# A change to a kernel

A Trainium2 kernel in raw Bass. Each change is traced through the code before it is run; then its result is given, and at the end why.

## The inputs

From the reference program:

~~~python
kernel_name = 'mk_flamingo_gated_d1_seqx_r4_d19e44'
~~~

The reference program's inputs, by name, type and shape:

~~~text
x: float32 [4, 512, 256]
ctx_768: float32 [4, 1024, 192]
g_xattn: float32 [1]
g_ffn: float32 [1]
L0_xattn_Wq: float32 [256, 256]
L0_xattn_bq: float32 [256]
L0_xattn_Wk: float32 [192, 256]
L0_xattn_bk: float32 [256]
L0_xattn_Wv: float32 [192, 256]
L0_xattn_bv: float32 [256]
L0_xattn_Wo: float32 [256, 256]
L0_xattn_bo: float32 [256]
L0_ffn_norm_weight: float32 [256]
L0_ffn_router_w: float32 [8, 256]
L0_ffn_sw1: float32 [256, 1024]
L0_ffn_sb1: float32 [1024]
L0_ffn_sw2: float32 [1024, 256]
L0_ffn_sb2: float32 [256]
L0_ffn_ew1: float32 [8, 256, 1024]
L0_ffn_eb1: float32 [8, 1024]
L0_ffn_ew2: float32 [8, 1024, 256]
L0_ffn_eb2: float32 [8, 256]
~~~

## The kernel

This version passes the check below. Parts that the changes do not touch are left out, as marked.

~~~python
from contextlib import ExitStack
import concourse.bass as bass
from concourse import mybir
ALU = mybir.AluOpType
ACT = mybir.ActivationFunctionType
AX = mybir.AxisListType
F32 = mybir.dt.float32
F32R = mybir.dt.float32r
BF16 = mybir.dt.bfloat16
I32 = mybir.dt.int32
U32 = mybir.dt.uint32
P = 128
# ... lines 13 to 19 left out
def flamingo_block(nc, x, ctx_kv, g_xattn, g_ffn, wq, bq, wk, bk, wv, bv, wo, bo,
                   norm_w, router_w, sw1, sb1, sw2, sb2, ew1, eb1, ew2, eb2, out):
    B, NQ, D = x.shape
    _, NK, CK = ctx_kv.shape
    E, _, H = ew1.shape
    HEADS, DH, BLK = 16, 16, 32
    PH = P // DH
# ... lines 27 to 30 left out
    KD = D // P
    CT = CK - P
    HM = H // P
    GROUPS = HEADS // 4
    CHUNK = 2 * P
# ... lines 36 to 38 left out
    LISTED = HALF + SLOTS
    CAP = B * NQ + CHUNK
    S, F, HF = "shared", "routed, two tiles of tokens", "routed, one tile of tokens"
# ... lines 42 to 46 left out
        kind, c = CHUNKS[i]
# ... lines 48 to 53 left out
        kind, j = ROUTED[s - 1]
# ... lines 55 to 61 left out
    DEEP = 7
    W_K, W_V, W_Q, W_O = range(4)
# ... lines 64 to 75 left out
    with ExitStack() as top:
        def sem(name):
            return top.enter_context(nc.semaphore(name))
        def sb(name, shape, dt=F32, scope=top):
# ... lines 80 to 82 left out
        wo_p = [sb(f"wo_p{i}", [P, KD, D], F32R) for i in range(2)]
        ident = sb("ident", [P, P])
        before = sb("before", [P, P])
        ones = sb("ones", [P, P])
        bo_bc = sb("bo_bc", [P, D])
        tanh_g = sb("tanh_g", [P, 2])
        g_bc = sb("g_bc", [P, 2])
        rw_t = sb("rw_t", [P, KD, E])
        bv_col = sb("bv_col", [P, KD])
# ... lines 92 to 106 left out
        one = ExitStack()
        raw = ExitStack()
        w_raw = sb("w_raw", [P, 4, 512], F32, raw)
# ... lines 110 to 119 left out
        bias_rows = sb("bias_rows", [P, P], F32, rows)
# ... lines 121 to 124 left out
        wq_p = [sb(f"wq_p{i}", [P, KD, D], F32R, qkv) for i in range(2)]
        wk_p = [sb(f"wk_p{i}", [P, 2, D], F32R, qkv) for i in range(2)]
        wv_p = [sb(f"wv_p{i}", [P, 2, D], F32R, qkv) for i in range(2)]
# ... lines 128 to 188 left out
        two = ExitStack()
        raw_0 = [sb(f"w{i}_raw0", [P, 2048], F32, two) for i in (1, 2)]
        h_p0 = [sb(f"h_p0{j}", [P, HM, CHUNK], F32R, two) for j in range(2)]
        w2_p01 = sb("w2_p01", [P, HM, D], F32R, two)
        h_p10 = sb("h_p10", [P, HM, CHUNK], F32R, two)
        xt_p0 = [sb(f"xt_p0{j}", [P, KD, CHUNK], F32R, two) for j in range(2)]
        w1_p0 = [sb(f"w1_p0{j}", [P, KD, H], F32R, two) for j in range(2)]
        w2_p00 = sb("w2_p00", [P, HM, D], F32R, two)
        h_p11 = sb("h_p11", [P, HM, CHUNK], F32R, two)
# ... lines 198 to 202 left out
        set_0 = dict(raw=raw_0, w1=w1_p0, w2=w2_p0)
        b1_sb = [sb(f"b1_sb{i}", [P, HM], F32, two) for i in range(3)]
# ... lines 205 to 220 left out
        set_1 = dict(raw=[sb(f"w{i}_raw1", [P, 2048], F32, two) for i in (1, 2)],
                     w1=[sb(f"w1_p1{j}", [P, KD, H], F32R, two) for j in range(2)],
                     w2=[sb(f"w2_p1{j}", [P, HM, D], F32R, two) for j in range(2)])
        sb("beside_after", [P, 320], F32, two)
        raw_2 = sb("w1_raw2", [P, 2048], F32, two)
        w1_raw = [raw[:, :].rearrange("p (k h) -> p k h", k=KD) for raw in (set_0["raw"][0], set_1["raw"][0], raw_2)]
        w2_raw = [w["raw"][1][:, :].rearrange("p (k d) -> p k d", k=HM) for w in (set_0, set_1)]
# ... lines 228 to 230 left out
        pv = top.enter_context(nc.psum_tensor("pv", [P, 512], F32))
        mb = top.enter_context(nc.psum_tensor("mb", [P, 512], F32))
        loaded_x = [sem(f"loaded_x{n}") for n in range(B)]
        loaded_w = [sem(f"loaded_w{i}") for i in range(3)]
        loaded_wo = sem("loaded_wo")
        loaded_bias = sem("loaded_bias")
# ... lines 237 to 242 stand in the diff
        max_done = sem("max_done")
        consts_set = sem("consts_set")
        sums_set = sem("sums_set")
        sums_done = sem("sums_done")
        w_split = sem("w_split")
        tanh_done = sem("tanh_done")
        dve_step = sem("dve_step")
        pool_step = sem("pool_step")
# ... lines 251 to 328 left out
        TX, TC, Q, K, V = range(5)
        PREP = []
        for n in range(B):
            PREP += [(n, TC, i) for i in range(4)]
            if n == 0:
                PREP += [(n, K, i) for i in range(4)] + [(n, V, i) for i in range(4)]
                continue
            if n == 1:
                PREP += [(0, TX, 0), (0, TX, 1), (1, K, 0), (1, K, 1), (0, Q, 0), (0, Q, 1)]
            else:
                PREP += [(n - 1, Q, 0), (n - 1, Q, 1), (n, K, 0), (n, K, 1)]
            if n < B - 1:
                PREP += [(n, K, 2), (n, K, 3), (n, V, 0), (n, V, 1), (n, TX, 0), (n, V, 2), (n, TX, 1), (n, V, 3)]
            else:
                PREP += [(n, TX, 0), (n, TX, 1), (n, K, 2), (n, K, 3), (n, Q, 0), (n, Q, 1),
                         (n, V, 0), (n, V, 1), (n, V, 2), (n, V, 3)]
        FILLS = len(PREP)
        STATS_AT = ((0, K, 0), (1, K, 0), (1, V, 2), (2, V, 0))
        STAGED = [(n, kind, j) for n, kind, j in PREP if kind in (Q, K)]
        STAGES = len(STAGED)
        BY_ACT = (TX, TC, Q, K)
# ... lines 350 to 356 stand in the diff
            return sum(not act_alone(k) for k in range(f + 1))
        def at(n, kind, j):
            return PREP.index((n, kind, j))
# ... lines 360 to 368 left out
        bias_bank = pv[:, :]
        WO, TN, LOGITS, PLACES = range(4)
        POST = ((WO, 0), (WO, 1), (TN, 0), (TN, 1), (LOGITS, 0), (PLACES, 0))
        NORM_BEFORE = POST.index((TN, 0))
# ... lines 373 to 392 left out
        def result_of(i, t):
            if i == len(CHUNKS) - 1 and t == 1:
                return hbank(HM // 2 * i)[:, 0:D]
            return result_bank(i)[:, t * D:(t + 1) * D]
        def mb_count(what):
            return (B - 1) * len(POST) + MB.index(what) + 1
# ... lines 399 to 401 left out
        def post_slot(b, s):
            return POST_AT.index(s) if b > 0 and s in POST_AT else None
        def after(n, kind, t):
            i = POST.index((kind, t))
            return n * len(POST) + i + 1 if n < B - 1 else mb_count((n, i))
        CHECKS = B * HEADS + 1 + KD
        STEPS = ("h0 h1 h2 h3 r0 r1 r2 r3".split(), "h0 h1 r0 h2 r1 h3 r2 r3".split())
# ... lines 409 to 420 left out
        def _(sp):
            def load(dst, src, done):
                sp.dma_start(dst, src).then_inc(done, 16)
            load(ctx_raw[0][:, :, 0:CK], ctx_t[0], loaded_ctx[0])
            for i, w in ((W_K, wk), (W_V, wv)):
                load(w_raw[:, i, 0:D], w[0:P, :], loaded_w[i])
                for rows in (slice(0, CT), slice(CT, 2 * CT)):
                    load(w_raw[rows, i, D:2 * D], w[P:CK, :], loaded_w[i])
                if i == W_K:
                    load(x_sb[:, 0:QT, :], x_t[0], loaded_x[0])
            load(w_raw[:, W_Q, :].rearrange("p (k n) -> p k n", k=KD), wq.rearrange("(k p) n -> p k n", p=P), loaded_w[W_Q])
            load(ctx_raw[1][:, :, 0:CK], ctx_t[1], loaded_ctx[1])
            for n in range(1, B):
                load(x_sb[:, n * QT:(n + 1) * QT, :], x_t[n], loaded_x[n])
            wo_rows = wo.rearrange("(a k g i d) n -> g i a d k n", a=2, k=KD, g=2, i=2)
            for j in range(4):
# ... lines 437 to 442 stand in the diff
                rows, first = (q_rows, q_first) if kind == Q else (k_rows, k_first)
                cols = slice(half * 512, half * 512 + 512)
                for part in range(2):
                    if part == 0:
# ... lines 447 to 449 left out
                    src = stage_p[s % DEEP][part][:, :].bitcast(F32)
                    if n:
                        sp.dma_start(rows[n, part, m * P:(m + 1) * P, cols], src).then_inc(stage_out[s % DEEP], 16)
                        continue
                    for blk, parts in enumerate(PASSES):
                        if parts[kind == Q] == part:
                            sp.dma_start(first[m, blk].rearrange("d q n -> (d q) n")[:, cols],
                                         src).then_inc(stage_out[s % DEEP], 16)
            def stack_loads(n, h, done):
# ... lines 459 to 464 left out
                return [(stack[64 * a + DH * blk:64 * a + DH * blk + DH, pairs, :].bitcast(F32),
                         rows[n, part].rearrange("(a d pair) n -> a d pair n", a=2, d=DH)[a, :, pairs, :], done)
                        for blk, parts in enumerate(((0, 0), (0, 1), (1, 0))) for a in range(2)
                        for rows, stack, part in ((k_rows, k_stack, parts[0]), (q_rows, q_stack, parts[1]))]
            def load_stacks(n, h, done):
                for dst, src, done in stack_loads(n, h, done):
                    load(dst, src, done)
            def next_stacks(n, h):
                sp.wait_ge(scores_done, 2 * KT * ((n - 1) * GROUPS + 2 * h + 2))
                load_stacks(n, h, stack_in[h])
            written = STAGED.index((0, Q, KD - 1)) + 1
            first = stack_loads(0, 0, stack_in[0]) + stack_loads(0, 1, stack_in[1])
# ... lines 477 to 483 stand in the diff
                    for _ in range(min(3, len(first))):
                        load(*first.pop(0))
            for one_load in first:
                load(*one_load)
# ... lines 488 to 490 left out
            load(nw_bc[:, :], norm_w.rearrange("(a n) -> a n", a=1).to_broadcast([P, D]), loaded_nw)
# ... lines 492 to 538 left out
            def load_biases(s):
# ... lines 540 to 544 left out
                if s >= 3:
                    sp.wait_ge(relu_done, relus(HM // 2 * last_of(s - 3) + HM // 2 - 1))
                    sp.wait_ge(y_read, last_of(s - 3) + 1)
                sp.dma_start(b1_sb[s % 3][:, :], c1).then_inc(biases_in[s % 3], 16)
                sp.dma_start(b2_sb[s % 3][:, :], c2.to_broadcast([P, D])).then_inc(biases_in[s % 3], 16)
            def load_slot(j):
                at, tiles = listed(j + 1), tiles_of(AHEAD + j)
                row = sp.value_load(slot_row[0:1, at:at + 1], min_val=0, max_val=E * CAP - CHUNK)
# ... lines 553 to 564 left out
            for e in range(E):
                row = sp.value_load(pad_row[0:1, e:e + 1], min_val=0, max_val=E * CAP - CHUNK)
# ... lines 567 to 592 left out
            with sp.If(used > FULL):
                sp.wait_ge(y_read, len(CHUNKS))
                for k in range(LATE):
# ... lines 596 to 599 left out
                    row = sp.value_load(slot_row[0:1, j:j + 1], min_val=0, max_val=E * CAP - CHUNK)
                    load(w1_raw[0], ew1[bass.ds(e, 1)].rearrange("e d h -> (e d) h").rearrange("(k p) h -> p k h", p=P), late_in)
                    load(w2_raw[0], ew2[bass.ds(e, 1)].rearrange("e h d -> (e h) d").rearrange("(k p) d -> p k d", p=P), late_in)
                    load(b1_sb[0][:, :], b1_cols[1:E + 1][bass.ds(e, 1)].rearrange("e p m -> (e p) m"), late_in)
                    load(b2_sb[0][:, :], eb2[bass.ds(e, 1), :].to_broadcast([P, D]), late_in)
                    load(x_in[0][:, :, :], slot_x[bass.ds(row, CHUNK), :].rearrange("(t p) d -> p t d", p=P), late_in)
                sp.wait_ge(late_out, 32 * LATE)
                sp.wait_ge(combined, T)
                for c in range(2):
                    load(y_all[c][:, :, :], y_late[c * B * NQ:(c + 1) * B * NQ].rearrange("(t p) d -> p t d", p=P), late_back)
                for t in range(T):
                    sp.wait_ge(late_combined, t + 1)
                    load(out_t[t // QT, t % QT], x_sb[:, t, :], stored)
# ... lines 613 to 622 left out
        def _(pool):
            count = [0]
            def step(ins):
                count[0] += 1
                ins.then_inc(pool_step, 1)
                pool.wait_ge(pool_step, count[0])
            def rsqrt(which, src, eps):
                step(nc.gpsimd.tensor_scalar(ra[:, :], src, eps, None, ALU.add))
                step(nc.gpsimd.tensor_tensor(rs[:, which, :], ra[:, :], half_neg[:, :], ALU.pow))
                step(nc.gpsimd.tensor_tensor(rt[:, :], rs[:, which, :], rs[:, which, :], ALU.mult))
                step(nc.gpsimd.tensor_tensor(rt[:, :], rt[:, :], ra[:, :], ALU.mult))
                step(nc.gpsimd.tensor_scalar(rt[:, :], rt[:, :], -0.5, 1.5, ALU.mult, ALU.add))
                return nc.gpsimd.tensor_tensor(rs[:, which, :], rs[:, which, :], rt[:, :], ALU.mult)
            rounds = [0]
            def wait_stats():
                rounds[0] += 1
                pool.wait_ge(stats_done, rounds[0])
# ... lines 640 to 645 stand in the diff
                    last = nc.gpsimd.tensor_scalar(normed[:, n * QT + t, 0:D], x_sb[:, n * QT + t, :], mv[:, 0, t, 0:1],
                                                   rs[:, 0, t:t + 1], ALU.subtract, ALU.mult)
                    if t < tiles - 1:
                        step(last)
                last.then_inc(xn_done, 1)
            def norm_mlp(n):
                wait_stats()
                var = mv[:, 1, :, 1]
                step(nc.gpsimd.tensor_scalar(ms[:, :], var, LN_EPS, RMS_EPS, ALU.add, ALU.mult))
                step(nc.gpsimd.tensor_tensor(ms[:, :], ms[:, :], var, ALU.add))
                rsqrt(1, ms[:, :], 0.0).then_inc(rstd_done, 1)
                pool.wait_ge(rstd_done, rounds[0])
            step(nc.gpsimd.memset(ident[:, :], 0.0))
            nc.gpsimd.affine_select(out=ident[:, :], in_=ident[:, :], compare_op=ALU.not_equal,
# ... lines 660 to 669 stand in the diff
                nc.gpsimd.tensor_copy(raw[:, :, CK:2 * P], raw[:, :, P:CK]).then_inc(ctx_twice, 1)
            twice(0)
            step(nc.gpsimd.memset(zero_t[:, :], 0.0))
            step(nc.gpsimd.memset(before[:, :], 1.0))
# ... lines 674 to 677 left out
                                allow_small_or_imprecise_dtypes=True))
            step(nc.gpsimd.iota(iota_s[:, :], pattern=[[1, LISTED]], base=0, channel_multiplier=0,
                                allow_small_or_imprecise_dtypes=True))
            step(nc.gpsimd.iota(normed[:, :, D].bitcast(I32), pattern=[[P, T]], base=0, channel_multiplier=1))
# ... lines 682 to 692 stand in the diff
            for n in range(B):
                pool.wait_ge(xn_done, n + 1)
                at_rows = x_sb[:, n * QT:(n + 1) * QT, :]
                nc.gpsimd.tensor_tensor(at_rows, at_rows, bo_bc[:, :].unsqueeze(1).to_broadcast([P, QT, D]),
# ... lines 697 to 732 left out
            with pool.If(used > FULL):
# ... lines 734 to 742 left out
                for k in range(LATE):
                    pool.wait_ge(late_hi, 2 * (k + 1))
                    nc.gpsimd.tensor_tensor(w2_p[0][1][:, :, :], w2_raw[0], w2_p[0][0][:, :, :].bitcast(F32),
                                            ALU.subtract).then_inc(late_w2, 1)
                    pool.wait_ge(late_result, k + 1)
                    for t in range(2):
                        pool.indirect_dma_start(out=y_late, out_offset=bass.IndirectOffsetOnAxis(ap=y_row[0][:, t:t + 1], axis=0),
                                                in_=y_sb[0][:, t, :], in_offset=None).then_inc(late_out, 16)
                    pool.wait_ge(late_out, 32 * (k + 1))
            with pool.Else():
# ... lines 753 to 758 stand in the diff
                             (bias_rows[2 * KD:2 * KD + HM, :], sb1.rearrange("(m p) -> m p", p=P)),
# ... lines 760 to 770 stand in the diff
                if kind not in BY_ACT and not act_alone(f):
                    continue
                act.wait_ge(fill_done, f + 1)
                bank = prep_bank(f)
                if kind == V:
                    nc.scalar.activation(v_sb[n][:, 2 * j:2 * j + 2, :, 0:DH].rearrange("p t h d -> p (t h) d"),
                                         bank.rearrange("p (h d) -> p h d", d=DH), ACT.Copy).then_inc(act_read, 1)
                    continue
                if kind == TX:
# ... lines 780 to 782 left out
                elif kind == TC:
# ... lines 784 to 786 left out
                else:
# ... lines 788 to 791 left out
                    if s == SQUARE_W:
                        act.wait_ge(loaded_w[W_V], 48)
                        act.wait_ge(sums_set, 1)
                        nc.scalar.activation(junk[:, 0:512], w_raw[:, W_V, :], ACT.Square,
# ... lines 796 to 800 left out
                    if s == 0:
                        act.wait_ge(sums_set, 1)
# ... lines 803 to 806 left out
                if (kind, j) == (TC, 3):
                    if n == 0:
                        act.wait_ge(sums_set, 1)
                    raw = ctx_raw[n % 2][:, :, 0:CK]
                    nc.scalar.activation(raw, raw, ACT.Square, accum_out=sums[:, n:n + 1]).then_inc(sums_done, 1)
                    squares += 1
# ... lines 813 to 823 stand in the diff
                act.wait_ge(raw1_in[s % 3], 16 * (s // 3 + 1))
                if s >= 2:
                    act.wait_ge(h_done, HM // 2 * (last_of(s - 2) + 1))
# ... lines 827 to 846 left out
            def feed_forward():
                nc.scalar.activation(relu_set[:, :], half_neg[:, :], ACT.Relu)
                for i, (chunk, c) in enumerate(CHUNKS):
                    s = set_of(i)
                    act.wait_ge(biases_in[s % 3], 32 * (s // 3 + 1))
                    for q in range(HM // 2):
                        f = i * (HM // 2) + q
# ... lines 854 to 860 left out
                        if one_tile(i):
                            ms, src, copy = range(4 * (q - 2), 4 * (q - 2) + 4), quarters(f), turned(f)
                            high = h_p[i % 2][0][:, :, 0:P]
                        else:
                            ms, src, copy = range(2 * q, 2 * q + 2), hps(f), h_f[f % 2]
                            high = h_p[i % 2][0]
                        for m in ms:
                            last = nc.scalar.activation(copy[:, m % len(ms), :], src[:, m % len(ms), :], ACT.Relu,
                                                        bias=b1_sb[s % 3][:, m:m + 1])
                        for m in ms:
                            last = nc.scalar.activation(high[:, m, :], src[:, m % len(ms), :], ACT.Relu,
# ... lines 872 to 889 left out
            with act.If(used > FULL):
                for k in range(LATE):
                    act.wait_ge(late_in, 80 * (k + 1))
                    for part, raw in ((w1_p[0][0], w1_raw[0]), (w2_p[0][0], w2_raw[0])):
                        nc.scalar.activation(part[:, :, :], raw, ACT.Copy).then_inc(late_hi, 1)
# ... lines 895 to 905 left out
        def _(dve):
            v = nc.vector
            count = [0]
            def step(ins):
                count[0] += 1
                ins.then_inc(dve_step, 1)
                return count[0]
            def settle():
                dve.wait_ge(dve_step, count[0])
            def split(hi, lo, src):
                step(v.tensor_copy(hi, src))
                settle()
                return v.tensor_tensor(lo, src, hi.bitcast(F32), ALU.subtract)
# ... lines 919 to 930 left out
            def ln_x_stats(n):
                dve.wait_ge(loaded_x[n], 16)
                if n:
                    dve.wait_ge(xn_done, n)
                for t in range(QT):
                    last = stats(0, n * QT + t, t)
                    if t < QT - 1:
                        step(last)
                last.then_inc(stats_done, 1)
                stat_rounds[0] += 1
# ... lines 941 to 974 left out
            def read_max(s):
                n, kind, j = STAGED[s]
                dst = q_max[:, n * KD + j:n * KD + j + 1] if kind == Q else k_max[:, n, j // 2, j % 2:j % 2 + 1]
                v.tensor_reduce(dst, stage_p[s % DEEP][0][:, :].bitcast(F32), AX.X, ALU.max,
                                apply_absolute_value=True).then_inc(max_done, 1)
            def check_ahead():
                dve.wait_ge(max_done, STAGES - KD)
                dve.wait_ge(sums_done, B + 2)
                dve.wait_ge(act_read, acts(at(B - 1, K, 3)))
# ... lines 984 to 986 left out
                shape = [P, B * KD, PH]
# ... lines 988 to 994 left out
            def check_parts():
# ... lines 996 to 998 left out
                v.tensor_tensor(bounds[:, 0:B * HEADS].rearrange("p (c q) -> p c q", q=PH), by_head[:, :, :],
                                q_max[:, :].unsqueeze(2).to_broadcast([P, B * KD, PH]), ALU.mult).then_inc(checks_done, 1)
# ... lines 1001 to 1007 left out
            def post(n, i):
                kind, t = POST[i]
                bank = filled()
                if kind == WO:
                    dve.wait_ge(bo_added, n + 1)
                    at_rows = x_sb[:, n * QT + 2 * t:n * QT + 2 * t + 2, :]
                    v.scalar_tensor_tensor(at_rows, bank[:, :].rearrange("p (t n) -> p t n", t=2), tanh_g[:, 0:1],
                                           at_rows, ALU.mult, ALU.add).then_inc(post_read, 1)
# ... lines 1016 to 1026 left out
                elif kind == LOGITS:
                    v.transpose(logits[:, :, :].rearrange("p t e -> p (t e)"), bank[:, 0:QT * BLK]).then_inc(post_read, 1)
# ... lines 1029 to 1081 left out
            def slot_counts():
# ... lines 1083 to 1093 left out
                step(v.scalar_tensor_tensor(odds, fulls, -2.0, n_halves[:, :], ALU.mult, ALU.add))
                settle()
                src, dst = n_slots, scan
                for back in (1, 2, 4, 8):
                    out_ = first[:, 1:2 * E + 1] if back == 8 else dst[:, :]
                    step(v.tensor_copy(out_[:, 0:back], src[:, 0:back]))
                    step(v.tensor_tensor(out_[:, back:2 * E], src[:, back:2 * E], src[:, 0:2 * E - back], ALU.add))
                    settle()
                    src, dst = dst, scan_2 if dst is scan else scan
            def slots():
                step(v.tensor_scalar(skipped[:, :], first[:, E:E + 1], float(HALF), None, ALU.min))
                step(v.tensor_scalar(last_slot[:, :], first[:, 2 * E:2 * E + 1], -1.0, None, ALU.add))
                step(v.tensor_scalar(row_0[:, E:2 * E], iota_e[:, :], float(CAP // CHUNK), None, ALU.mult))
                step(v.scalar_tensor_tensor(row_0[:, 0:E], iota_e[:, :], float(CAP // CHUNK), fulls, ALU.mult, ALU.add))
                settle()
                step(v.tensor_tensor(n_used[:, :], first[:, 2 * E:2 * E + 1], skipped[:, :], ALU.subtract))
# ... lines 1110 to 1112 left out
                step(v.tensor_tensor(row_0[:, :], row_0[:, :], first[:, 0:2 * E], ALU.subtract))
                settle()
                shape = [P, LISTED, 2 * E - 1]
                step(v.tensor_tensor(row_step[:, :], row_0[:, 1:2 * E], row_0[:, 0:2 * E - 1], ALU.subtract))
                step(v.tensor_tensor(reached[:, :, :], slot_n[:, :].unsqueeze(2).to_broadcast(shape),
                                     first[:, 1:2 * E].unsqueeze(1).to_broadcast(shape), ALU.is_ge))
# ... lines 1119 to 1121 left out
                step(v.tensor_tensor(reached[:, :, :], reached[:, :, :],
                                     row_step[:, :].unsqueeze(1).to_broadcast(shape), ALU.mult))
                step(v.tensor_scalar(slot_wrap[:, :], slot_ef[:, :], float(E), float(-E), ALU.is_ge, ALU.mult))
# ... lines 1125 to 1131 left out
                step(v.tensor_scalar(slot_n[:, :], slot_n[:, :], float(CHUNK), None, ALU.mult))
                settle()
                v.tensor_copy(slot_row[:, :], slot_n[:, :]).then_inc(slots_done, 1)
            def norm_mlp(n):
                dve.wait_ge(rstd_done, stat_rounds[0])
                dve.wait_ge(loaded_nw, 16)
                for t in range(QT):
                    step(v.tensor_scalar(normed[:, n * QT + t, 0:D], x_sb[:, n * QT + t, :], mv[:, 1, t, 0:1],
                                         rs[:, 1, t:t + 1], ALU.subtract, ALU.mult))
                settle()
# ... lines 1142 to 1148 stand in the diff
                if (n, kind, j) == (0, K, 0):
                    dve.wait_ge(b1_read, 1)
# ... lines 1151 to 1181 stand in the diff
                        last = v.tensor_scalar(normed[:, t, 0:D], x_sb[:, t, :], mv[:, 0, t, 0:1], rs[:, 0, t:t + 1],
                                               ALU.subtract, ALU.mult)
                    last.then_inc(first_normed, 1)
                if (n, kind, j) == CHECK_1:
# ... lines 1186 to 1201 left out
            def heads_out(g):
                k = g // 2
                step(v.reciprocal(r_sum[g % 2][:, :], o_q[g % 2][:, :, DH]))
                settle()
                step(v.tensor_tensor(on_q[k][:, :, g % 2, :], o_q[g % 2][:, :, 0:DH],
                                     r_sum[g % 2][:, :].unsqueeze(2).to_broadcast([P, NQ // BLK, DH]), ALU.mult))
                settle()
                if g % 2:
                    step(v.transpose(o_c[k][:, :], on_q[k][:, :, :, :].rearrange("p q g d -> p (q g d)")))
                    settle()
                    step(v.tensor_scalar(on_p[0][:, k, :], o_c[k][:, :], bv_col[:, k:k + 1], None, ALU.add))
                    settle()
                    v.scalar_tensor_tensor(on_p[1][:, k, :], o_c[k][:, :], bv_col[:, k:k + 1],
                                           on_p[0][:, k, :].bitcast(F32), ALU.add, ALU.subtract).then_inc(on_split, 1)
            def split_x(i):
# ... lines 1217 to 1223 left out
                if i >= 2:
                    dve.wait_ge(h_done, (i - 1) * HM // 2)
                src = bank[:, 0:KD * P * tiles].rearrange("p (k n) -> p k n", k=KD)
                split(xt_p[i % 2][0][:, :, 0:P * tiles], xt_p[i % 2][1][:, :, 0:P * tiles], src).then_inc(post_read, 1)
# ... lines 1228 to 1233 left out
            def w1_low(s):
                dve.wait_ge(w1_hi, s + 1)
                v.tensor_tensor(w1_p[s % 2][1][:, :, :], w1_raw[s % 3],
                                w1_p[s % 2][0][:, :, :].bitcast(F32), ALU.subtract).then_inc(w1_lo, 1)
            def w2_low(s):
                dve.wait_ge(w2_hi, s + 1)
                v.tensor_tensor(w2_p[s % 2][1][:, :, :], w2_raw[s % 2],
                                w2_p[s % 2][0][:, :, :].bitcast(F32), ALU.subtract).then_inc(w2_lo, 1)
# ... lines 1242 to 1261 left out
            def general_attention():
# ... lines 1263 to 1288 left out
                v.tensor_scalar(keep[:, 0:1], keep[:, 1:2], -1.0, 1.0, ALU.mult, ALU.add).then_inc(slow_num, 1)
                dve.wait_ge(slow_keep, 1)
                slowly(v.tensor_scalar(keep[:, 0:1], keep[:, 1:2], -1.0, 1.0, ALU.mult, ALU.add))
                for b in range(B):
                    for s in range(WS):
                        w = b * WS + s
                        for i in range(2):
# ... lines 1296 to 1307 left out
                            v.tensor_tensor(clip[i][:, :, :], clip[i][:, :, :], high[i][:, :, :],
                                            ALU.subtract).then_inc(slow_logits, 1)
# ... lines 1310 to 1347 left out
            def split_h(i, q):
                f = i * (HM // 2) + q
                dve.wait_ge(relu_done, relus(f))
                if one_tile(i):
                    hi, lo = (h_p[i % 2][k][:, 4 * (q - 2):4 * (q - 2) + 4, 0:P] for k in range(2))
                    src = turned(f)
                else:
                    hi, lo = (h_p[i % 2][k][:, 2 * q:2 * q + 2, :] for k in range(2))
                    src = h_f[f % 2][:, :, :]
                v.tensor_tensor(lo, src, hi.bitcast(F32), ALU.subtract).then_inc(h_split, 1)
# ... lines 1358 to 1361 left out
            def read_y(i):
# ... lines 1363 to 1373 left out
                else:
                    step(v.tensor_tensor(y_sb[i % 2][:, :, :], y, b2, ALU.add))
                    settle()
                    v.scalar_tensor_tensor(x_sb[:, 2 * c:2 * c + 2, :], y_sb[i % 2][:, :, :], tanh_g[:, 1:2],
                                           x_sb[:, 2 * c:2 * c + 2, :], ALU.mult, ALU.add).then_inc(y_read, 1)
                dve.wait_ge(y_read, i + 1)
            def base_last():
# ... lines 1381 to 1384 left out
                v.scalar_tensor_tensor(at_rows, b2_sb[s % 3][:, :].unsqueeze(1).to_broadcast([P, 2, D]), tanh_g[:, 1:2],
                                       at_rows, ALU.mult, ALU.add).then_inc(last_based, 1)
            def read_last():
# ... lines 1388 to 1390 left out
                for t, ready, count_, read in ((0, first_tile_done, 1, first_tile_read), (1, y_done, i + 1, y_read)):
                    dve.wait_ge(ready, count_)
                    v.scalar_tensor_tensor(x_sb[:, 2 * c + t, :], result_of(i, t), tanh_g[:, 1:2], x_sb[:, 2 * c + t, :],
                                           ALU.mult, ALU.add).then_inc(read, 1)
# ... lines 1395 to 1457 left out
            with dve.If(used > FULL):
                for k in range(LATE):
                    dve.wait_ge(late_in, 80 * (k + 1))
                    dve.wait_ge(late_hi, 2 * k + 1)
                    v.tensor_tensor(w1_p[0][1][:, :, :], w1_raw[0], w1_p[0][0][:, :, :].bitcast(F32),
                                    ALU.subtract).then_inc(late_w1, 1)
# ... lines 1464 to 1472 left out
                    v.tensor_tensor(y_sb[0][:, :, :], pv[:, :].rearrange("p (t n) -> p t n", t=2),
                                    b2_sb[0][:, :].unsqueeze(1).to_broadcast([P, 2, D]), ALU.add).then_inc(late_result, 1)
                dve.wait_ge(late_back, 32)
                for t in range(T):
# ... lines 1477 to 1479 left out
                    v.scalar_tensor_tensor(x_sb[:, t, :], y_all[1][:, t, :], w_top[:, t, 1:2],
                                           x_sb[:, t, :], ALU.mult, ALU.add).then_inc(late_combined, 1)
# ... lines 1482 to 1484 left out
        def _(pe):
# ... lines 1486 to 1502 left out
            def prep(f):
                n, kind, j = PREP[f]
                dst = prep_bank(f)
# ... lines 1506 to 1525 left out
                elif kind == Q:
                    pe.wait_ge(w_split, 3)
                    pe.wait_ge(dve_read, reads(at(n, TX, KD - 1)))
                    last = product(dst, lambda a, k: wq_p[a][:, k, j * P:(j + 1) * P], lambda a, k: xn_p[a][:, k, :])
                elif kind == K:
                    m, half = j % 2, j // 2
                    pe.wait_ge(w_split, 1)
                    pe.wait_ge(dve_read, reads(at(n, TC, 2 * half + 1)))
# ... lines 1534 to 1536 left out
                elif kind == V:
                    pe.wait_ge(w_split, 2)
# ... lines 1539 to 1543 left out
            def post(n, i):
                kind, t = POST[i]
                dst = bank()
                if kind == WO:
                    pe.wait_ge(on_split, KD * (n + 1))
                    for u in range(2):
                        cols = slice((2 * t + u) * P, (2 * t + u + 1) * P)
                        last = product(dst[:, u * D:(u + 1) * D], lambda a, k: on_p[a][:, k, cols],
                                       lambda a, k: wo_p[a][:, k, :])
                elif kind == TN:
                    pe.wait_ge(normed_done, n + 1)
                    for u in range(2):
                        for k in range(KD):
                            at = (u * KD + k) * P
                            last = nc.tensor.transpose(dst[:, at:at + P],
                                                       normed[:, n * QT + 2 * t + u, k * P:(k + 1) * P], ident[:, :])
                elif kind == PLACES:
                    pe.wait_ge(masks_done, n + 1)
                    m = mask_s[:, :, :].rearrange("p t e -> p (t e)")
                    mm(dst[:, 0:QT * E], before[:, :], m, start=True, stop=True)
                    last = mm(dst[:, QT * E:2 * QT * E], ones[:, :], m, start=True, stop=True)
                else:
                    pe.wait_ge(post_read, after(n, TN, 1))
                    for k in range(KD):
                        for j in range(P // BLK):
                            cols = slice(BLK * j, BLK * (j + 1))
                            last = mm(dst[BLK * j:BLK * j + E, 0:QT * BLK].rearrange("e (t c) -> e t c", c=BLK),
                                      rw_t[:, k, :], n_t[:, :, k, cols], start=(k == 0), stop=(k == KD - 1))
                last.then_inc(post_done, 1)
            def score(dst, i, a, g, kt):
                rows = slice(64 * a, 64 * a + ROWS)
                return mm(dst[:, a, :], k_stack[rows, 2 * g + i, kt * P:(kt + 1) * P],
# ... lines 1576 to 1595 left out
            def values(w, probs):
# ... lines 1597 to 1603 left out
                for j in range(4):
                    last = mm(pv[32 * j:32 * j + DH + 1, :], v_sb[b][:, kt, HEADS // 2 * (j % 2) + 2 * g + j // 2, :],
                              probs[w % len(probs)][j // 2][:, j % 2, :], start=(kt == 0), stop=(kt == KT - 1))
                last.then_inc(pv_done, 1)
# ... lines 1608 to 1616 stand in the diff
            last.then_inc(b1_read, 1)
            for f in range(4, FILLS):
                if f == 6:
                    pe.wait_ge(b1_read, 2)
                if PREP[f] == (B - 1, V, 3):
                    pe.wait_ge(checks_done, 2)
# ... lines 1623 to 1628 stand in the diff
                        pair_scores(u, scores_done)
            def turn_x(i):
                dst = bank()
                chunk, c = CHUNKS[i]
# ... lines 1633 to 1637 left out
                for k in range(KD):
                    for t in range(tiles):
                        src = (normed[:, 2 * c + t, k * P:(k + 1) * P] if chunk == S
                               else x_in[r % 2][:, t, k * P:(k + 1) * P])
                        at = (tiles * k + t) * P
                        last = nc.tensor.transpose(dst[:, at:at + P], src, ident[:, :])
# ... lines 1644 to 1708 left out
            def results(i, e):
                s = set_of(i)
                if e == 0:
                    pe.wait_ge(w2_lo, s + 1)
                    pe.wait_ge(h_split, (i + 1) * HM // 2)
# ... lines 1714 to 1730 left out
            def feed_forward():
                for i in range(len(CHUNKS)):
                    for q in range(EIGHTHS):
# ... lines 1734 to 1738 left out
                        kind, part = STEPS[one_tile(i)][q]
# ... lines 1740 to 1797 left out
~~~

## The check

Each version is built for the chip and then run in the instruction-level simulator with its race detector on. The run must end, and the outputs must be finite and agree with the reference within bounds. A version can fail by a data race, a semaphore race, a deadlock, NaN or inf, wrong values, a read of memory that it has not written, or a refusal by the build. The simulator fills memory that was never written with NaN and refuses most reads of bytes that still belong to an earlier tile. The race detector takes semaphore waits and drains, with what follows from them, as order. Queue order serves between TensorE's matmuls and transposes, except in the row-tile case below; on another engine it does not order a compute instruction's write after an earlier compute instruction's read, whatever the distance. It also counts as data races, when nothing orders them, two engines on one PSUM bank and 32-partition quadrant, reads included; two matmuls from different row tiles of one tiling mode into one bank and quadrant; and two Pool instructions in which different Q7 cores both read or both write the same 16 partitions, the cores being counted from each operand's start partition. A wait on an engine's compute instruction covers its earlier compute instructions. Most reads of SBUF or PSUM bytes last written under another tensor's name are refused, padding included.

## Change 1, to the kernel above

~~~diff
--- before.py
+++ after.py
@@ -237,6 +237,9 @@
         bias_sorted = sem("bias_sorted")
         loaded_small = sem("loaded_small")
         loaded_nw = sem("loaded_nw")
+        loaded_bv = sem("loaded_bv")
+        wo_split = sem("wo_split")
+        w_zero = sem("w_zero")
         loaded_ctx = [sem(f"loaded_ctx{i}") for i in range(2)]
         ctx_twice = sem("ctx_twice")
         ident_set = sem("ident_set")
@@ -350,7 +353,8 @@
         CHECK_1, CHECK_2, SQUARE_W = (B - 1, Q, 0), (B - 1, V, 0), 3
         SUMS = B + 2 + STAGES - KD
         def act_alone(f):
-            return PREP[f][1] == V and PREP[f][2] % 2 == 1
+            n, kind, j = PREP[f]
+            return kind == V and (n < B - 1 or j < 2)
         def acts(f):
             return sum(PREP[k][1] in BY_ACT or act_alone(k) for k in range(f + 1))
         def reads(f):
@@ -437,6 +441,12 @@
                 for g in range(2):
                     at_p = BLK * j + DH * g
                     load(w_raw[at_p:at_p + DH, W_O, :].rearrange("p (k n) -> p k n", k=KD), wo_rows[g, j // 2, j % 2], loaded_wo)
+            bv_parts = bv.rearrange("(l k u h d) -> k h l u d", l=2, k=KD, u=2, h=2)
+            for k in range(KD):
+                for h in range(2):
+                    for i in range(2):
+                        at_p = 64 * h + BLK * i
+                        load(bv_col[at_p:at_p + BLK, k:k + 1], bv_parts[k, h, i].unsqueeze(2), loaded_bv)
             def write_rows(s):
                 n, kind, j = STAGED[s]
                 m, half = (j, 0) if kind == Q else (j % 2, j // 2)
@@ -477,7 +487,8 @@
             for s in range(STAGES):
                 write_rows(s)
                 if s == written + 1:
-                    sp.wait_ge(w_split, 4)
+                    sp.wait_ge(w_split, 3)
+                    sp.wait_ge(wo_split, 1)
                     for i in range(DEEP):
                         sp.wait_ge(stage_out[i], outs(i, written))
                 if s > written:
@@ -640,6 +651,8 @@
             def norm_x(n):
                 wait_stats()
                 rsqrt(0, mv[:, 0, :, 1], LN_EPS).then_inc(rstd_done, 1)
+                if n == 0:
+                    twice(1)
                 pool.wait_ge(rstd_done, rounds[0])
                 tiles = QT if n else QT // 2
                 for t in range(tiles):
@@ -660,10 +673,10 @@
                                     fill=1.0, base=0, pattern=[[-1, P]], channel_multiplier=1).then_inc(ident_set, 1)
             step(nc.gpsimd.memset(half_neg[:, :], -0.5))
             nc.gpsimd.memset(sums[:, :], 0.0).then_inc(sums_set, 1)
-            def row(v):
-                return v.rearrange("(a n) -> a n", a=1).to_broadcast([P, v.shape[0]])
-            for dst, src in ((bo_bc[:, :], row(bo)), (g_bc[:, 0:1], row(g_xattn)), (g_bc[:, 1:2], row(g_ffn))):
-                pool.dma_start(dst, src).then_inc(loaded_small, 16)
+            pool.wait_ge(sums_set, 1)
+            step(nc.gpsimd.memset(wk_p[1][CT:P, 1, :].bitcast(F32), 0.0))
+            nc.gpsimd.memset(wv_p[1][CT:P, 1, :].bitcast(F32), 0.0).then_inc(w_zero, 1)
+            pool.wait_ge(w_zero, 1)
             def twice(n):
                 pool.wait_ge(loaded_ctx[n % 2], 16 * (n // 2 + 1))
                 raw = ctx_raw[n % 2]
@@ -682,11 +695,18 @@
             for v in v_sb:
                 step(nc.gpsimd.memset(v[:, :, :, DH:DH + 1], 1.0))
             pool.nop().then_inc(consts_set, 1)
-            twice(1)
+            def split_wo():
+                pool.wait_ge(loaded_wo, 16 * 8)
+                raw = w_raw[:, W_O, :].rearrange("p (k n) -> p k n", k=KD)
+                step(nc.gpsimd.tensor_copy(wo_p[0][:, :, :], raw))
+                nc.gpsimd.tensor_tensor(wo_p[1][:, :, :], raw, wo_p[0][:, :, :].bitcast(F32),
+                                        ALU.subtract).then_inc(wo_split, 1)
             for n in range(B):
                 norm_x(n)
                 if n + 2 < B:
                     twice(n + 2)
+                if n == 0:
+                    split_wo()
             pool.wait_ge(flag_done, 1)
             pool.wait_ge(tanh_done, 1)
             step(nc.gpsimd.tensor_scalar(bo_bc[:, :], bo_bc[:, :], tanh_g[:, 0:1], None, ALU.mult))
@@ -753,6 +773,8 @@
                 pass
         @block.scalar
         def _(act):
+            def row(v):
+                return v.rearrange("(a n) -> a n", a=1).to_broadcast([P, v.shape[0]])
             nb = HM * (E + 1)
             for dst, src in ((qk_rows[0:KD, :], bq.rearrange("(k p) -> k p", p=P)),
                              (qk_rows[KD:2 * KD, :], bk.rearrange("(k p) -> k p", p=P)),
@@ -760,11 +782,9 @@
                              (bias_rows[2 * KD + HM:2 * KD + nb, :], eb1.rearrange("e (m p) -> (e m) p", p=P)),
                              (rw_rows[:, :], router_w)):
                 act.dma_start(dst, src).then_inc(loaded_bias, 16)
-            bv_parts = bv.rearrange("(l k u h d) -> k h l u d", l=2, k=KD, u=2, h=2)
-            for k in range(KD):
-                for h in range(2):
-                    act.dma_start(bias_rows[2 * KD + nb + k:2 * KD + nb + k + 1, 64 * h:64 * h + 64], bv_parts[k, h]
-                                  ).then_inc(loaded_bias, 16)
+            for dst, src in ((bo_bc[:, :], row(bo)),
+                             (g_bc[:, 0:1], row(g_xattn)), (g_bc[:, 1:2], row(g_ffn))):
+                act.dma_start(dst, src).then_inc(loaded_small, 16)
             s = 0
             squares = 0
             for f, (n, kind, j) in enumerate(PREP):
@@ -813,11 +833,12 @@
                     if n + 2 < B:
                         act.wait_ge(sums_done, squares)
                         act.dma_start(raw, ctx_t[n + 2]).then_inc(loaded_ctx[n % 2], 16)
-                if (n, kind, j) == (0, TX, 1):
-                    act.wait_ge(loaded_small, 16 * 3)
+                if (n, kind, j) == (B - 2, K, 0):
+                    act.wait_ge(loaded_bv, 16 * 8)
                     nc.scalar.activation(junk[:, 512:512 + KD], bv_col[:, :], ACT.Square,
                                          accum_out=sums[:, B + 1:B + 2]).then_inc(sums_done, 1)
                     squares += 1
+            act.wait_ge(loaded_small, 16 * 3)
             nc.scalar.activation(tanh_g[:, :], g_bc[:, :], ACT.Tanh).then_inc(tanh_done, 1)
             act.wait_ge(b1_out, 16)
             def w1_high(s):
@@ -1142,7 +1163,7 @@
                 at_rows = normed[:, n * QT:(n + 1) * QT, 0:D]
                 v.tensor_tensor(at_rows, at_rows, nw_bc[:, :].unsqueeze(1).to_broadcast([P, QT, D]),
                                 ALU.mult).then_inc(normed_done, 1)
-            SPLIT_AT = {(0, TC, 0): (W_K, wk_p), (0, K, 0): (W_V, wv_p), (0, K, 1): (W_Q, wq_p), (1, TC, 0): (W_O, wo_p)}
+            SPLIT_AT = {(0, TC, 0): (W_K, wk_p), (0, K, 0): (W_V, wv_p), (0, V, 1): (W_Q, wq_p)}
             dve.wait_ge(ident_set, 1)
             step(v.tensor_reduce(head_of[:, :], ident[:, :].rearrange("p (d q) -> p q d", q=PH), AX.X, ALU.add))
             for f, (n, kind, j) in enumerate(PREP):
@@ -1151,31 +1172,37 @@
                     nb = HM * (E + 1)
                     step(v.tensor_copy(b1_all[:, :, :], bias_bank[:, 2 * KD:2 * KD + nb].rearrange("p (s m) -> p s m", s=E + 1)))
                     step(v.tensor_copy(qk_col[:, :], bias_bank[:, 0:2 * KD]))
-                    step(v.tensor_copy(bv_col[:, :], bias_bank[:, 2 * KD + nb:3 * KD + nb]))
                     v.tensor_copy(rw_t[:, :, :], bias_bank[:, P:P + KD * E].rearrange("p (k e) -> p k e", k=KD)
                                   ).then_inc(b1_read, 1)
+                if (n, kind, j) in STATS_AT:
+                    ln_x_stats(STATS_AT.index((n, kind, j)))
                 if (n, kind, j) in SPLIT_AT:
                     i, w = SPLIT_AT[n, kind, j]
-                    if i == W_O:
-                        dve.wait_ge(loaded_wo, 16 * 8)
+                    dve.wait_ge(loaded_w[i], 16 if i == W_Q else 48)
+                    if i in (W_K, W_Q):
+                        raw = w_raw[:, i, :].rearrange("p (k m q d) -> p k m d q", k=KD, d=DH, q=PH)
+                        hi, lo = (part[:, :, :].rearrange("p k (m d q) -> p k m d q", d=DH, q=PH) for part in w)
                     else:
-                        dve.wait_ge(loaded_w[i], 16 if i == W_Q else 48)
-                    if i in (W_K, W_Q):
-                        raw = w_raw[:, i, :].rearrange("p (c q d) -> p c d q", d=DH, q=PH)
-                        last = split(*[part[:, :, :].rearrange("p k (m d q) -> p (k m) d q", d=DH, q=PH) for part in w], raw)
+                        raw = w_raw[:, i, :].rearrange("p (k n) -> p k n", k=KD)
+                        hi, lo = (part[:, :, :] for part in w)
+                    if i == W_Q:
+                        for k in range(KD):
+                            step(v.tensor_copy(hi[:, k], raw[:, k]))
+                        settle()
+                        for k in range(KD):
+                            last = v.tensor_tensor(lo[:, k], raw[:, k], hi[:, k].bitcast(F32), ALU.subtract)
                     else:
-                        last = split(w[0][:, :, :], w[1][:, :, :], w_raw[:, i, :].rearrange("p (k n) -> p k n", k=2))
-                    if i in (W_K, W_V):
-                        step(last)
+                        dve.wait_ge(w_zero, 1)
+                        for k in range(KD):
+                            step(v.tensor_copy(hi[:, k], raw[:, k]))
                         settle()
-                        last = v.tensor_scalar(w[1][CT:P, 1, :], w[0][CT:P, 1, :].bitcast(F32), 0.0, None, ALU.mult)
+                        step(v.tensor_tensor(lo[:, 0], raw[:, 0], hi[:, 0].bitcast(F32), ALU.subtract))
+                        last = v.tensor_tensor(lo[0:CT, 1], raw[0:CT, 1], hi[0:CT, 1].bitcast(F32), ALU.subtract)
                     last.then_inc(w_split, 1)
                 if (n, kind, j) == (0, TC, 0):
-                    dve.wait_ge(loaded_bias, 16 * 9)
+                    dve.wait_ge(loaded_bias, 80)
                     v.tensor_copy(bias_rows[0:2 * KD, :].rearrange("k (d q) -> k d q", q=PH),
                                   qk_rows[:, :].rearrange("k (q d) -> k d q", q=PH)).then_inc(bias_sorted, 1)
-                if (n, kind, j) in STATS_AT:
-                    ln_x_stats(STATS_AT.index((n, kind, j)))
                 if (n, kind, j) == (0, V, 0):
                     dve.wait_ge(rstd_done, 1)
                     for t in range(QT // 2, QT):
@@ -1608,9 +1635,9 @@
             pe.wait_ge(ident_set, 1)
             for f in range(4):
                 prep(f)
-            pe.wait_ge(loaded_bias, 16 * 9)
+            pe.wait_ge(loaded_bias, 80)
             pe.wait_ge(bias_sorted, 1)
-            nrows = HM * (E + 1) + 3 * KD
+            nrows = HM * (E + 1) + 2 * KD
             nc.tensor.transpose(bias_bank[:, 0:nrows], bias_rows[0:nrows, :], ident[0:nrows, 0:nrows])
             for k in range(KD):
                 last = nc.tensor.transpose(bias_bank[:, P + k * E:P + (k + 1) * E], rw_rows[:, k * P:(k + 1) * P], ident[0:E, 0:E])
@@ -1623,6 +1650,7 @@
                 prep(f)
                 if PREP[f] == (B - 1, V, 1):
                     pe.wait_ge(consts_set, 1)
+                    pe.wait_ge(wo_split, 1)
                     pe.wait_ge(checks_done, 1)
                     mm(mb[0:1, 0:CHECKS], ones[:, 0:1], bounds[:, :], start=True, stop=True).then_inc(checks_sum, 1)
                     for u in range(3):
~~~

### Trace

1. Hunks in order.
- Semaphores `loaded_bv`, `wo_split`, `w_zero` are added.
- `act_alone` gives ACT every V fill for n < B-1, and j < 2 for the last n.
- SP issues 8 loads into `bv_col`.
- SP's wait at `s == written + 1` becomes `w_split` 3 plus `wo_split` 1.
- Pool moves `twice(1)` into `norm_x(0)`, zeroes partitions CT:P of `wk_p[1]` and `wv_p[1]`, drops three DMAs and gains `split_wo`.
- ACT issues the `loaded_small` DMAs, drops four bv DMAs, moves the bv square to (B-2, K, 0), and waits for `loaded_small` before the tanh.
- DVE drops the `bv_col` copy, moves the stats before the splits, moves W_Q to (0, V, 1), drops W_O, and splits by k.
- PE takes `loaded_bias` 80, fewer rows, and a `wo_split` wait.

2. Sizes. `STATS_AT` has four entries, so B=4. D=256 and KD=2. The loads fill rows 0:CT and CT:2CT, and the memset and `raw[:, :, CK:2 * P]` from `P:CK` give CT=64, CK=192.

3. `act_alone`. V fills with n=0,1,2 go to ACT alone. For n=3, j=0,1 go to ACT and j=2,3 to DVE. ACT skips exactly when `kind not in BY_ACT and not act_alone(f)`. `acts` and `reads` use the same predicate, so the counts move with it. The DVE hooks for (0,V,0), (0,V,1), (1,V,2) and (2,V,0) stand at the top of the loop body, before any visible skip. The PE waits on the reuse of a fill's bank and on `v_sb` are left out; printed waits on `act_read` and `dve_read` all go through `acts()` or `reads()`.

4. `bv_col` contents. The old transpose put bv at partition 64h + 32l + 16u + d. The new load uses `at_p = 64*h + 32*i`, with `bv_parts[k, h, i]` = [u, d] = 2×16. Partition 64h+32i+16u+d receives the same element. The four (h,i) pairs give starts 0, 32, 64, 96, so all 128 partitions of both columns are written. The destination is [32,1] and the source [2,16,1], 32 elements each. The removed DMA paired [1,64] with [2,2,16], so equal shapes are not demanded. The destination's partitions stay in dim 0, so the rule about partition steps in later dims is not broken.

5. Who orders `bv_col` reads? Eight loads give 128, and ACT waits `loaded_bv` 16*8 in full. `heads_out` on DVE has no direct wait. `check_ahead` does `dve.wait_ge(sums_done, B + 2)` = 6, made of 4 ctx squares, W_V and bv. It can reach 6 only after the bv square, which follows the 128. CHECK_1 = (3,Q,0) precedes attention, so the read is ordered. `squares` counts only squares issued earlier on the same engine, so moving the bv square later keeps the waits for ctx reloads exact.

6. Does the late bv square write `junk` after its memory is reused? It now runs at STAGED index 12, after SP begins stack loads at s=9. The declaration of `junk` is left out. `SUMS = B + 2 + STAGES - KD` reserves a column per stage up to the last Q. The printed lines show no overlap, and columns 512:514 are apart from the W_V square's 0:512.

7. `loaded_bias`: two `qk_rows`, sb1, eb1, `rw_rows` = 5 DMAs = 80. DVE and PE both wait 80. `nrows` loses KD, and columns 2KD:2KD+nb still feed `b1_all`. `loaded_small`: three DMAs, 48. Tanh waits 48, and Pool touches `bo_bc` only after `tanh_done`, so the order holds.

8. Pool memset of partitions 64:128. The cores count from start partition 64, so core 0 writes where core 4 writes in full-height instructions. `pool.wait_ge(sums_set, 1)` stands before, `step` between, and `pool.wait_ge(w_zero, 1)` after. All neighbours are separated. Bytes: DVE writes lo[:,0] and lo[0:64,1]; Pool writes lo[64:128,1] for each of K and V. Together they cover the tile. PE reads after `w_split`, whose instruction follows DVE's `w_zero` wait. The F32 view of an F32R tile holds 0.0, which is exact in either format; whether the builder wants an F32R producer is not shown, though the stacks are also written through `.bitcast(F32)`.

9. DVE split views. `p (k m q d) -> p k m d q`: 512 = 2·2·8·16. `[:, k]` is [P, 2, 16, 8], three free dims, matching `hi[:, k]`. The values equal the old ones with (k m) merged. `settle()` separates hi writes from lo reads, so same-engine read-after-write is covered, as the Trainium skill requires for VectorE. For K and V, lo[:,0] is stepped and the last instruction increments `w_split`; for Q the first subtract is earlier than the incrementing one and is covered.

10. `w_split` order: W_K at (0,TC,0) gives 1, W_V at (0,K,0) gives 2, W_Q at (0,V,1) gives 3. PE waits 1 for K, 2 for V, 3 for Q; (0,Q,0) comes in the n=1 part. No cycle.

11. `mv` reuse: DVE reads `mv` at (0,V,0) and rewrites it at (1,K,0). The old settle at (1,TC,0) is gone. The W_Q split at (0,V,1) has `settle()` on instructions issued after that read, which closes it.

12. Pool sequence: `stats_done` 1 comes from DVE (0,K,0), needing `loaded_x[0]`. Then `rstd_done` is raised, and `twice(1)` needs `loaded_ctx[1]`, loaded by SP without a wait. PE needs `ctx_twice` 2 only for n=1 fills. DVE at (0,V,0) needs only `rstd_done` 1. `twice(2)` needs the ACT reload issued at (0,TC,3). `split_wo` needs `loaded_wo` 128, which SP issues unconditionally. Nothing loops back.

13. `split_wo`: reads SBUF, writes F32R in SBUF, legal for Pool; `step` waits between the copy and the subtract. Overwriting `w_raw`: at s=9 SP waits `w_split` 3, `wo_split` 1 and all stages through (0,Q,1), which also places DVE and ACT past the old W_O point. SP at s=9 waiting on Pool does not starve a stage that Pool needs. DVE's later waits on `xn_done` also cover `split_wo`.

14. `wo_p` on PE: the wo split is no longer DVE's own work, but `pe.wait_ge(wo_split, 1)` at (3,V,1) stands before the scores and every WO post. ACT work released by `scores_done` inherits it.

15. Forecast: a pass. The riskiest new access is the DVE read of loaded `bv_col`, closed by `dve.wait_ge(sums_done, B + 2)`; next is `wo_p` on PE, closed by its `wo_split` wait. What remains is the place of `junk`, the left-out bank waits, and the builder's view of the F32 memset.

Verdict before the run: it passes the check (chance of passing: 82 in 100).

### Result

The version passed the check. It also gave the right result on a Trainium2 chip.

## Why change 1 passed

A near version failed with a data race:

~~~text
RaceCondition: Serialization hazard (Pool instruction with Q7 core 4 writing SBUF partitions 64-79 then Pool instruction with Q7 core 0 writing SBUF partitions 64-79): the earlier instruction is Pool instruction #9 and engine Pool is only synchronized with Pool instructions through #8 when the current instruction issues; two Q7 cores both reading, or both writing, the same 16 SBUF partitions at the same time can corrupt data and hang the Pool engine (seen on trn2 hardware). Make the Pool engine wait for the earlier instruction's completion before it issues the current one.
Earlier instruction:
[cut]
~~~

From that version to this one:

~~~diff
--- before.py
+++ after.py
@@ -674,6 +674,8 @@
             step(nc.gpsimd.memset(half_neg[:, :], -0.5))
             nc.gpsimd.memset(sums[:, :], 0.0).then_inc(sums_set, 1)
+            pool.wait_ge(sums_set, 1)
             step(nc.gpsimd.memset(wk_p[1][CT:P, 1, :].bitcast(F32), 0.0))
             nc.gpsimd.memset(wv_p[1][CT:P, 1, :].bitcast(F32), 0.0).then_inc(w_zero, 1)
+            pool.wait_ge(w_zero, 1)
             def twice(n):
                 pool.wait_ge(loaded_ctx[n % 2], 16 * (n // 2 + 1))
~~~

The place where the change could most easily have broken is the pair of new Pool memsets on `wk_p[1][CT:P, 1, :]` and `wv_p[1][CT:P, 1, :]`. Both start at partition CT = 64. In a Pool compute instruction the cores count from the operand's start partition, so core 0 writes partitions 64-79 there. In a full-height instruction such as `nc.gpsimd.memset(sums[:, :], 0.0)`, core 4 writes them. The message states the rule: two cores must not both write the same 16 partitions unless Pool has waited for the earlier instruction. The different destination tensors do not matter.

The near version lacks both Pool waits. Its message has core 4 writing, then core 0, with Pool synchronized only through the instruction before the earlier one. The printed part of the message names no tensors. The likely pair is the `sums` memset, which follows the stepped `half_neg` memset, and the `wk_p` memset. `pool.wait_ge(sums_set, 1)` removes it.

The `step` on the `wk_p` memset separates the two new memsets. `pool.wait_ge(w_zero, 1)` guards the opposite order, core 0 in the `wv_p` memset and then core 4 in the copy of `twice(0)`. No run of a version lacking only that wait is shown.

This version passed the check and gave the right result on the chip.

The trace in hindsight. The forecast was right. Step 8 decided it: it counted the cores from partition 64 and named the wait on each side of the memsets. Step 15 nevertheless ranked `bv_col` and `wo_p` as riskier.

Step 6 is false in "a column per stage up to the last Q". STAGES is 24 and KD is 2, so 22 stages are reserved, ending at (3,K,3); both Q stages of the last n are outside.

Steps 3, 5, 6 and 12 rest partly on left-out lines: the bank waits, any `sums_done` increments in the stage branch, the place of `junk`, and the PE wait on `ctx_twice`. The pass settles these for the check, and also that the builder accepts the F32 memset and the [32,1] load.

To carry over. When a change adds a Pool instruction whose operand starts at a partition other than 0, count its Q7 cores from that start and check for a Pool completion wait or an explicit drain between it and each neighbour in which another core reads the same 16 partitions that it reads, or writes the same 16 that it writes, even in a different tensor.
